# Start-up and early-unit schedule of the DLRM tower kernel: split loading of the first one-hot group, unit order, delayed sums, and rebuild waits

A Trainium2 kernel in raw Bass, reviewed for correctness before it was run.

## The reference

~~~python
import numpy as np
import jax
import jax.numpy as jnp
def _softmax(x, axis=-1):
    return jax.nn.softmax(x, axis=axis)
def _gelu(x):
    return jax.nn.gelu(x, approximate=True)
def _silu(x):
    return jax.nn.silu(x)
def _sigmoid(x):
    return jax.nn.sigmoid(x)
def _layernorm(x, axis=-1, eps=1e-05):
    m = jnp.mean(x, axis=axis, keepdims=True)
    v = jnp.var(x, axis=axis, keepdims=True)
    return (x - m) / jnp.sqrt(v + eps)
def _scatter_add(tgt, idx, src, axis=0):
    return tgt.at[idx].add(src)
def _segment_sum(src, seg, n):
    return jax.ops.segment_sum(src, seg, n)
kernel_name = 'mk_dlrm_tower_d1_rec_r8_ed173d'
def setup_inputs(seed: int=0):
    np.random.seed(seed)
    _w = jnp.asarray
    def _rec_inputs():
        import jax
        import jax.numpy as jnp
        _tk = jax.random.key(seed)
        dense_ctx = jax.random.normal(jax.random.fold_in(_tk, 190), (512, 16), jnp.float32)
        ids = jnp.stack([jax.random.randint(jax.random.fold_in(_tk, 200 + f), (512,), 0, v, jnp.int32) for f, v in enumerate([12500, 1000, 12500, 1000, 12500, 1000, 1250, 12500, 1250, 1000, 1250, 125000, 12500, 1250, 125000, 12500, 12500, 1000, 1250, 1000, 12500, 1000, 12500, 1000, 1000, 1250, 12500, 1250, 1250, 1000, 125000, 125000, 12500, 12500, 1250, 125000, 125000, 1250, 1000, 1250])], axis=1)
        tbl_0 = 0.05 * jax.random.normal(jax.random.fold_in(_tk, 500 + 0), (12500, 32), jnp.float32)
        tbl_1 = 0.05 * jax.random.normal(jax.random.fold_in(_tk, 500 + 1), (1000, 32), jnp.float32)
        tbl_2 = 0.05 * jax.random.normal(jax.random.fold_in(_tk, 500 + 2), (12500, 32), jnp.float32)
        tbl_3 = 0.05 * jax.random.normal(jax.random.fold_in(_tk, 500 + 3), (1000, 32), jnp.float32)
        tbl_4 = 0.05 * jax.random.normal(jax.random.fold_in(_tk, 500 + 4), (12500, 32), jnp.float32)
        tbl_5 = 0.05 * jax.random.normal(jax.random.fold_in(_tk, 500 + 5), (1000, 32), jnp.float32)
        tbl_6 = 0.05 * jax.random.normal(jax.random.fold_in(_tk, 500 + 6), (1250, 32), jnp.float32)
        tbl_7 = 0.05 * jax.random.normal(jax.random.fold_in(_tk, 500 + 7), (12500, 32), jnp.float32)
        tbl_8 = 0.05 * jax.random.normal(jax.random.fold_in(_tk, 500 + 8), (1250, 32), jnp.float32)
        tbl_9 = 0.05 * jax.random.normal(jax.random.fold_in(_tk, 500 + 9), (1000, 32), jnp.float32)
        tbl_10 = 0.05 * jax.random.normal(jax.random.fold_in(_tk, 500 + 10), (1250, 32), jnp.float32)
        tbl_11 = 0.05 * jax.random.normal(jax.random.fold_in(_tk, 500 + 11), (125000, 32), jnp.float32)
        tbl_12 = 0.05 * jax.random.normal(jax.random.fold_in(_tk, 500 + 12), (12500, 32), jnp.float32)
        tbl_13 = 0.05 * jax.random.normal(jax.random.fold_in(_tk, 500 + 13), (1250, 32), jnp.float32)
        tbl_14 = 0.05 * jax.random.normal(jax.random.fold_in(_tk, 500 + 14), (125000, 32), jnp.float32)
        tbl_15 = 0.05 * jax.random.normal(jax.random.fold_in(_tk, 500 + 15), (12500, 32), jnp.float32)
        tbl_16 = 0.05 * jax.random.normal(jax.random.fold_in(_tk, 500 + 16), (12500, 32), jnp.float32)
        tbl_17 = 0.05 * jax.random.normal(jax.random.fold_in(_tk, 500 + 17), (1000, 32), jnp.float32)
        tbl_18 = 0.05 * jax.random.normal(jax.random.fold_in(_tk, 500 + 18), (1250, 32), jnp.float32)
        tbl_19 = 0.05 * jax.random.normal(jax.random.fold_in(_tk, 500 + 19), (1000, 32), jnp.float32)
        tbl_20 = 0.05 * jax.random.normal(jax.random.fold_in(_tk, 500 + 20), (12500, 32), jnp.float32)
        tbl_21 = 0.05 * jax.random.normal(jax.random.fold_in(_tk, 500 + 21), (1000, 32), jnp.float32)
        tbl_22 = 0.05 * jax.random.normal(jax.random.fold_in(_tk, 500 + 22), (12500, 32), jnp.float32)
        tbl_23 = 0.05 * jax.random.normal(jax.random.fold_in(_tk, 500 + 23), (1000, 32), jnp.float32)
        tbl_24 = 0.05 * jax.random.normal(jax.random.fold_in(_tk, 500 + 24), (1000, 32), jnp.float32)
        tbl_25 = 0.05 * jax.random.normal(jax.random.fold_in(_tk, 500 + 25), (1250, 32), jnp.float32)
        tbl_26 = 0.05 * jax.random.normal(jax.random.fold_in(_tk, 500 + 26), (12500, 32), jnp.float32)
        tbl_27 = 0.05 * jax.random.normal(jax.random.fold_in(_tk, 500 + 27), (1250, 32), jnp.float32)
        tbl_28 = 0.05 * jax.random.normal(jax.random.fold_in(_tk, 500 + 28), (1250, 32), jnp.float32)
        tbl_29 = 0.05 * jax.random.normal(jax.random.fold_in(_tk, 500 + 29), (1000, 32), jnp.float32)
        tbl_30 = 0.05 * jax.random.normal(jax.random.fold_in(_tk, 500 + 30), (125000, 32), jnp.float32)
        tbl_31 = 0.05 * jax.random.normal(jax.random.fold_in(_tk, 500 + 31), (125000, 32), jnp.float32)
        tbl_32 = 0.05 * jax.random.normal(jax.random.fold_in(_tk, 500 + 32), (12500, 32), jnp.float32)
        tbl_33 = 0.05 * jax.random.normal(jax.random.fold_in(_tk, 500 + 33), (12500, 32), jnp.float32)
        tbl_34 = 0.05 * jax.random.normal(jax.random.fold_in(_tk, 500 + 34), (1250, 32), jnp.float32)
        tbl_35 = 0.05 * jax.random.normal(jax.random.fold_in(_tk, 500 + 35), (125000, 32), jnp.float32)
        tbl_36 = 0.05 * jax.random.normal(jax.random.fold_in(_tk, 500 + 36), (125000, 32), jnp.float32)
        tbl_37 = 0.05 * jax.random.normal(jax.random.fold_in(_tk, 500 + 37), (1250, 32), jnp.float32)
        tbl_38 = 0.05 * jax.random.normal(jax.random.fold_in(_tk, 500 + 38), (1000, 32), jnp.float32)
        tbl_39 = 0.05 * jax.random.normal(jax.random.fold_in(_tk, 500 + 39), (1250, 32), jnp.float32)
        _rk = jax.random.fold_in(_tk, 7)
        W_top1 = 0.0354441 * jax.random.normal(jax.random.fold_in(_tk, 801), (796, 512), jnp.float32)
        W_top2 = 0.0441942 * jax.random.normal(jax.random.fold_in(_tk, 802), (512, 256), jnp.float32)
        W_top3 = 0.0625 * jax.random.normal(jax.random.fold_in(_tk, 803), (256, 1), jnp.float32)
        b_top1 = jnp.zeros((512,), jnp.float32)
        b_top2 = jnp.zeros((256,), jnp.float32)
        return (dense_ctx, ids, tbl_0, tbl_1, tbl_2, tbl_3, tbl_4, tbl_5, tbl_6, tbl_7, tbl_8, tbl_9, tbl_10, tbl_11, tbl_12, tbl_13, tbl_14, tbl_15, tbl_16, tbl_17, tbl_18, tbl_19, tbl_20, tbl_21, tbl_22, tbl_23, tbl_24, tbl_25, tbl_26, tbl_27, tbl_28, tbl_29, tbl_30, tbl_31, tbl_32, tbl_33, tbl_34, tbl_35, tbl_36, tbl_37, tbl_38, tbl_39, W_top1, b_top1, W_top2, b_top2, W_top3)
    dense_ctx, ids, tbl_0, tbl_1, tbl_2, tbl_3, tbl_4, tbl_5, tbl_6, tbl_7, tbl_8, tbl_9, tbl_10, tbl_11, tbl_12, tbl_13, tbl_14, tbl_15, tbl_16, tbl_17, tbl_18, tbl_19, tbl_20, tbl_21, tbl_22, tbl_23, tbl_24, tbl_25, tbl_26, tbl_27, tbl_28, tbl_29, tbl_30, tbl_31, tbl_32, tbl_33, tbl_34, tbl_35, tbl_36, tbl_37, tbl_38, tbl_39, W_top1, b_top1, W_top2, b_top2, W_top3 = _rec_inputs()
    def _L0_rec_setup():
        import jax, jax.numpy as jnp
        import numpy as np
        NUM_FIELDS = 40
        EMBED_DIM = 32
        BATCH = 512
        NUM_PAIRS = NUM_FIELDS * (NUM_FIELDS - 1) // 2
        key = jax.random.key(seed)
        k1, k2 = jax.random.split(key)
        inputs = jax.random.normal(k1, (BATCH, NUM_FIELDS, EMBED_DIM), dtype=jnp.float32)
        std = (2.0 / (EMBED_DIM + EMBED_DIM)) ** 0.5
        bilinear_matrices = jax.random.normal(k2, (NUM_PAIRS, EMBED_DIM, EMBED_DIM), dtype=jnp.float32) * std
        return {'inputs': inputs, 'bilinear_matrices': bilinear_matrices}
    _L0_rec_all = _L0_rec_setup()
    _L0_rec_in = {k: v for k, v in _L0_rec_all.items() if k in ('bilinear_matrices',)}
    del _L0_rec_all
    return {'dense_ctx': dense_ctx, 'ids': ids, 'tbl_0': tbl_0, 'tbl_1': tbl_1, 'tbl_2': tbl_2, 'tbl_3': tbl_3, 'tbl_4': tbl_4, 'tbl_5': tbl_5, 'tbl_6': tbl_6, 'tbl_7': tbl_7, 'tbl_8': tbl_8, 'tbl_9': tbl_9, 'tbl_10': tbl_10, 'tbl_11': tbl_11, 'tbl_12': tbl_12, 'tbl_13': tbl_13, 'tbl_14': tbl_14, 'tbl_15': tbl_15, 'tbl_16': tbl_16, 'tbl_17': tbl_17, 'tbl_18': tbl_18, 'tbl_19': tbl_19, 'tbl_20': tbl_20, 'tbl_21': tbl_21, 'tbl_22': tbl_22, 'tbl_23': tbl_23, 'tbl_24': tbl_24, 'tbl_25': tbl_25, 'tbl_26': tbl_26, 'tbl_27': tbl_27, 'tbl_28': tbl_28, 'tbl_29': tbl_29, 'tbl_30': tbl_30, 'tbl_31': tbl_31, 'tbl_32': tbl_32, 'tbl_33': tbl_33, 'tbl_34': tbl_34, 'tbl_35': tbl_35, 'tbl_36': tbl_36, 'tbl_37': tbl_37, 'tbl_38': tbl_38, 'tbl_39': tbl_39, 'W_top1': W_top1, 'b_top1': b_top1, 'W_top2': W_top2, 'b_top2': b_top2, 'W_top3': W_top3, 'L0_rec_bilinear_matrices': _L0_rec_in['bilinear_matrices']}
def reference(dense_ctx, ids, tbl_0, tbl_1, tbl_2, tbl_3, tbl_4, tbl_5, tbl_6, tbl_7, tbl_8, tbl_9, tbl_10, tbl_11, tbl_12, tbl_13, tbl_14, tbl_15, tbl_16, tbl_17, tbl_18, tbl_19, tbl_20, tbl_21, tbl_22, tbl_23, tbl_24, tbl_25, tbl_26, tbl_27, tbl_28, tbl_29, tbl_30, tbl_31, tbl_32, tbl_33, tbl_34, tbl_35, tbl_36, tbl_37, tbl_38, tbl_39, W_top1, b_top1, W_top2, b_top2, W_top3, L0_rec_bilinear_matrices):
    import jax
    import jax.numpy as jnp
    def _L0_rec_ref(inputs, bilinear_matrices):
        import jax, jax.numpy as jnp
        import numpy as np
        NUM_FIELDS = 40
        EMBED_DIM = 32
        BATCH = 512
        NUM_PAIRS = NUM_FIELDS * (NUM_FIELDS - 1) // 2
        num_fields = inputs.shape[1]
        iidx, jidx = jnp.triu_indices(num_fields, k=1)
        xi = inputs[:, iidx, :]
        xj = inputs[:, jidx, :]
        out = jnp.einsum('bpd,pde,bpe->bp', xi, bilinear_matrices, xj)
        return out
    e = jnp.stack([tbl_0[ids[:, 0]], tbl_1[ids[:, 1]], tbl_2[ids[:, 2]], tbl_3[ids[:, 3]], tbl_4[ids[:, 4]], tbl_5[ids[:, 5]], tbl_6[ids[:, 6]], tbl_7[ids[:, 7]], tbl_8[ids[:, 8]], tbl_9[ids[:, 9]], tbl_10[ids[:, 10]], tbl_11[ids[:, 11]], tbl_12[ids[:, 12]], tbl_13[ids[:, 13]], tbl_14[ids[:, 14]], tbl_15[ids[:, 15]], tbl_16[ids[:, 16]], tbl_17[ids[:, 17]], tbl_18[ids[:, 18]], tbl_19[ids[:, 19]], tbl_20[ids[:, 20]], tbl_21[ids[:, 21]], tbl_22[ids[:, 22]], tbl_23[ids[:, 23]], tbl_24[ids[:, 24]], tbl_25[ids[:, 25]], tbl_26[ids[:, 26]], tbl_27[ids[:, 27]], tbl_28[ids[:, 28]], tbl_29[ids[:, 29]], tbl_30[ids[:, 30]], tbl_31[ids[:, 31]], tbl_32[ids[:, 32]], tbl_33[ids[:, 33]], tbl_34[ids[:, 34]], tbl_35[ids[:, 35]], tbl_36[ids[:, 36]], tbl_37[ids[:, 37]], tbl_38[ids[:, 38]], tbl_39[ids[:, 39]]], axis=1)
    z = _L0_rec_ref(e, L0_rec_bilinear_matrices)
    z = z.reshape(z.shape[0], -1)
    h = jnp.concatenate([z, dense_ctx], axis=1)
    h = jnp.maximum(h @ W_top1 + b_top1, 0.0)
    h = jnp.maximum(h @ W_top2 + b_top2, 0.0)
    y = h @ W_top3
    return y
_drawn_inputs = setup_inputs
def setup_inputs(seed=0):
    import zlib
    import numpy as np
    out = dict(_drawn_inputs(seed))
    spreads = {'b_top1': (0.0, 0.1), 'b_top2': (0.0, 0.1)}
    factors = {'tbl_0': 3.545,
     'tbl_1': 3.496,
     'tbl_2': 3.452,
     'tbl_3': 2.998,
     'tbl_4': 3.186,
     'tbl_5': 3.057,
     'tbl_6': 3.445,
     'tbl_7': 3.457,
     'tbl_8': 2.914,
     'tbl_9': 3.097,
     'tbl_10': 3.108,
     'tbl_11': 3.366,
     'tbl_12': 2.848,
     'tbl_13': 3.184,
     'tbl_14': 3.05,
     'tbl_15': 3.273,
     'tbl_16': 3.224,
     'tbl_17': 3.118,
     'tbl_18': 3.545,
     'tbl_19': 3.353,
     'tbl_20': 2.893,
     'tbl_21': 3.4,
     'tbl_22': 3.086,
     'tbl_23': 3.026,
     'tbl_24': 3.35,
     'tbl_25': 3.405,
     'tbl_26': 3.024,
     'tbl_27': 3.334,
     'tbl_28': 3.02,
     'tbl_29': 3.127,
     'tbl_30': 3.025,
     'tbl_31': 2.921,
     'tbl_32': 3.287,
     'tbl_33': 3.074,
     'tbl_34': 3.175,
     'tbl_35': 3.076,
     'tbl_36': 3.409,
     'tbl_37': 3.197,
     'tbl_38': 3.402,
     'tbl_39': 3.211}
    for name, (base, spread) in spreads.items():
        noise = np.random.default_rng([zlib.crc32(name.encode()), seed]).standard_normal(out[name].shape)
        drawn = base * np.exp(spread * noise) if base else spread * noise
        out[name] = jnp.asarray(drawn.astype(out[name].dtype))
    for name, factor in factors.items():
        out[name] = (out[name] * factor).astype(out[name].dtype)
    return out
~~~

## The kernel before

This version passed the check below.

~~~python
from contextlib import ExitStack
import numpy as np
import concourse.bass as bass
from concourse import mybir
F32 = mybir.dt.float32
I32 = mybir.dt.int32
I16 = mybir.dt.int16
U16 = mybir.dt.uint16
U8 = mybir.dt.uint8
BF16 = mybir.dt.bfloat16
ALU = mybir.AluOpType
ACT = mybir.ActivationFunctionType
P = 128
BATCH, FIELDS, DIM, DENSE = 512, 40, 32, 16
BT = BATCH // P
G = P // DIM
GROUPS = FIELDS // G
COUPLES = GROUPS // 2
SPLIT = (5, 0)
UNITS = GROUPS * GROUPS // 2 - 1
PER_BLOCK = DIM // G
BLOCKS = -(-UNITS // PER_BLOCK)
FIRST_UNITS = UNITS - (BLOCKS - 1) * PER_BLOCK
N1, N2 = 512, 256
M1, M2 = N1 // P, N2 // P
FIELD = [
    [1, 3, 5, 9], [17, 19, 21, 23], [0, 2, 4, 7], [6, 8, 10, 13], [12, 15, 16, 20],
    [18, 25, 27, 28], [22, 26, 32, 33], [11, 14, 30, 31], [35, 36, 24, 29], [38, 34, 37, 39],
]
HOT_POS = [0, 1, 3, 5]
HOT_ROWS = [8, 8, 10, 10]
HOTS = len(HOT_POS)
MAX_ROWS = max(HOT_ROWS)
ROUND = [(o, r) for o in range(HOTS) for r in range(HOT_ROWS[o])]
GATHER_POS = [t for t in range(GROUPS) if t not in HOT_POS]
GATHERS = len(GATHER_POS)
CHUNKS = BATCH // DIM
UNIT = []
for c in range(COUPLES):
    UNIT += [(t, u) for t in (2 * c, 2 * c + 1) for u in range(2 * c) if (t, u) != SPLIT]
    UNIT += [(2 * c, 2 * c), (2 * c + 1, 2 * c + 1)]
FREE_ROW = [1, 0, 1, 2, 3]
STARS = [
    [None, "a0 a2 a3 b0", "a0 a3 b0 b1", "a0 b0 b1 b2", "a0 b1 b2 b3", "a0 a1 b2 b3", "a0 a1 a2 b3", "a0 a1 a2 a3"],
    ["a1 a2 a3 b0", None, "a1 a3 b0 b1", "a1 b0 b1 b2", "a1 b1 b2 b3", "a0 a1 b2 b3", "a0 a1 a2 b3", "a0 a1 a2 a3"],
    ["a1 a2 a3 b0", "a2 a3 b0 b1", None, "a2 b0 b1 b2", "a2 b1 b2 b3", "a0 a2 b2 b3", "a0 a1 a2 b3", "a0 a1 a2 a3"],
    ["a3 b0 b1 b2", "a0 a3 b0 b1", "a0 a1 a3 b0", None, "a3 b1 b2 b3", "a2 a3 b2 b3", "a1 a2 a3 b3", "a0 a1 a2 a3"],
]
MIX_RING = 2
def leaves(g, s):
    star = STARS[FREE_ROW[g // 2]][G * (g % 2) + s]
    return star and [(g - g % 2 + "ab".index(v[0]), int(v[1])) for v in star.split()]
def mix_row(g, s):
    free = FREE_ROW[g // 2]
    return s - (s > free) if g % 2 == 0 else s
def mix_slot(g, s):
    return GROUPS + 3 * (g % (2 * MIX_RING)) + mix_row(g, s)
def partner(t, u, s):
    if t != u:
        return t
    if t % 2 == 0 and s == FREE_ROW[t // 2]:
        return SPLIT[0] if t > 0 else t
    if t % 2 == 1 and s == G - 1:
        return t ^ 1
    return mix_slot(t, s)
def moving(t, u, s):
    return SPLIT[1] if t == u and 0 < t and t % 2 == 0 and s == FREE_ROW[t // 2] else u
def place(t, u, s):
    return s ^ int(partner(t, u, s & ~1) > partner(t, u, s | 1))
def mix_pieces(g):
    pieces = []
    for s in range(G):
        if leaves(g, s) is None or (g % 2 == 1 and s == G - 1):
            continue
        for jj, (source, q) in enumerate(leaves(g, s)):
            if jj > 0 and pieces[-1][2] == source and pieces[-1][3] + pieces[-1][4] == q:
                pieces[-1][4] += 1
            else:
                pieces.append([mix_slot(g, s), jj, source, q, 1])
    return pieces
HEAD_AFTER = 2
REST_AFTER = 4
MATS_EARLY = 4
W1_EARLY = 5
Y_SLOTS = 3
PROD_UNITS = 4
LAG = 2
WARM = 14
HOT_RING = 6
UPPER_LEAD = 2
BY_SCALAR = {14: 0, 33: 1}
ONES_RING = 2
EARLY_UNIT = {31: 0, 34: 1}
PIECE_RING = 2
HOT_BANK = [(0, 1), (2, 3), (4, 5), (6, 7)]
MAT_CHUNKS = [2, 2, 4, 4, 6, 6, 8, 8, 9]
MAT0 = [sum(MAT_CHUNKS[:c]) for c in range(len(MAT_CHUNKS) + 1)]
SEL_COLS = DIM - G
L1_HALF = BATCH // 2
L1_STEP = [(b, m) for b in range(1, BLOCKS - 1) for m in range(M1)]
LATE_SLOT = [(2 * UNITS - 3 + n) % Y_SLOTS for n in range(Y_SLOTS)]
LATE_BANK = [2 * LATE_SLOT[1], 2 * LATE_SLOT[1] + 1, 2 * LATE_SLOT[0], 2 * LATE_SLOT[0] + 1]
L2_BANK = [2 * LATE_SLOT[2], 2 * LATE_SLOT[2] + 1]
QUARTERS = 4
AFTER = {
    "l1": sorted([*range(11, UNITS), 45, 48]),
    "turn": [1, 8, 17, 23, 31, 39],
}
def place_of(k):
    if k < FIRST_UNITS:
        return 0, k
    b, r = divmod(k - FIRST_UNITS, PER_BLOCK)
    return b + 1, r
def last_unit(b):
    return FIRST_UNITS + b * PER_BLOCK - 1
def schedule():
    steps = []
    for k in range(UNITS + LAG):
        if k < UNITS:
            steps.append(("unit", k))
        if k >= LAG:
            steps.append(("sum", k - LAG))
            b, r = place_of(k - LAG)
            if k - LAG == last_unit(b):
                steps.append(("z", b))
        steps += [("l1", n) for n, after in enumerate(AFTER["l1"]) if after == k]
    return steps
def picked(o):
    return sum(HOT_ROWS[:o + 1])
def first_round(o):
    return sum(HOT_ROWS[:o])
def bass_dlrm_tower(nc, ids, rows, hot_ids, numbers, negatives, hot_tables, dense, mats, w1, b1, w2, b2, w3, select, out):
    steps = schedule()
    def x_there(engine, t):
        if t in HOT_POS:
            engine.wait_ge(x_out, 2 * HOT_POS.index(t) + 2)
        else:
            engine.wait_ge(turned, GATHER_POS.index(t) + 1)
    vector_rounds = [j for j in range(len(ROUND)) if j not in BY_SCALAR]
    scalar_rounds = [j for j in range(len(ROUND)) if j in BY_SCALAR]
    with ExitStack() as ctx:
        def sb(name, shape, dt=F32):
            return ctx.enter_context(nc.sbuf_tensor(name, shape, dt))
        def ps(name, shape, dt=F32):
            return ctx.enter_context(nc.psum_tensor(name, shape, dt))
        def sem(name):
            return ctx.enter_context(nc.semaphore(name))
        ids_sb = sb("ids_sb", [P, 2, GATHERS * CHUNKS], I32)
        row = sb("row", [P, GATHERS * CHUNKS], I32)
        x_rows = sb("x_rows", [P, GATHERS, CHUNKS, DIM])
        xt = sb("xt", [P, GROUPS + 3 * 2 * MIX_RING, BATCH])
        m_sb = sb("m_sb", [P, UNITS, P])
        prod = sb("prod", [P, PROD_UNITS, G, BATCH])
        z_t = sb("z_t", [P, BLOCKS, BATCH])
        y = sb("y", [P, P])
        w2_sb = sb("w2_sb", [P, M1, N2])
        w3_sb = sb("w3_sb", [P, M2, DIM])
        b1_sb = sb("b1_sb", [P, M1])
        b2_sb = sb("b2_sb", [P, M2])
        sel = sb("sel", [P, SEL_COLS + DIM])
        hot_id = sb("hot_id", [P, HOTS, G * BATCH], I16)
        number = sb("number", [P, HOTS, MAX_ROWS])
        negative = sb("negative", [P, len(BY_SCALAR) + 1])
        hot = sb("hot", [P, HOT_RING, G, BATCH], BF16)
        table = sb("table", [P, HOTS, G, MAX_ROWS * DIM])
        plane = sb("plane", [P, PIECE_RING, 2, G, MAX_ROWS * DIM], BF16)
        layer_cols = hot_id[:].rearrange("p o c -> p (o c)").bitcast(F32)
        h1 = layer_cols[:, 0:M1 * BATCH].rearrange("p (m b) -> p m b", m=M1)
        h2 = layer_cols[:, M1 * BATCH:(M1 + M2) * BATCH].rearrange("p (c b) -> p c b", c=M2)
        weight_cols = table[:].rearrange("p o f c -> p (o f c)")
        w1_sb = weight_cols[:, 0:BLOCKS * N1].rearrange("p (b n) -> p b n", b=BLOCKS)
        hot_cols = hot[:].rearrange("p n f c -> p (n f c)").bitcast(F32)
        plane_cols = plane[:].rearrange("p n s f c -> p (n s f c)").bitcast(F32)
        row_cols = x_rows[:].rearrange("p g c d -> p (g c d)")
        part_sb = [None, None, hot_cols[:, 0:M1 * BATCH], hot_cols[:, M1 * BATCH:2 * M1 * BATCH], plane_cols[:, 0:M1 * BATCH],
                   row_cols[:, 0:M1 * BATCH]]
        part_free = [None, None, None, None, None, 4]
        def ones(j):
            if j in BY_SCALAR:
                n = 2 * (scalar_rounds.index(j) % ONES_RING)
                return z_t[:, 1 + n:3 + n, :].rearrange("p b c -> p (b c)").bitcast(BF16).rearrange(
                    "p (f c) -> p f c", f=G)
            return hot[:, vector_rounds.index(j) % HOT_RING, :, :]
        def upper(words):
            return words.bitcast(BF16).rearrange("p f (c two) -> p f c two", two=2)[:, :, :, 1]
        def low_byte(words, n):
            return words.bitcast(U8).rearrange("p f (c four) -> p f c four", four=4)[:, :, :, n]
        def halves(words, dt):
            return words.bitcast(dt).rearrange("p (b two) -> p b two", two=2)
        y_ps = ps("y_ps", [P, 2 * Y_SLOTS, BATCH])
        z_ps = ps("z_ps", [P, BATCH])
        t_ps = ps("t_ps", [P, BATCH])
        def hot_bank(o, which):
            n = HOT_BANK[o][which]
            return y_ps[:, n, :] if n < 2 * Y_SLOTS else (z_ps[:] if n == 2 * Y_SLOTS else t_ps[:])
        ids_in = sem("ids_in")
        cleared = sem("cleared")
        ones_half = sem("ones_half")
        ones_done = sem("ones_done")
        row_done = sem("row_done")
        number_in = sem("number_in")
        negative_in = sem("negative_in")
        hot_id_in = [sem(f"hot_id_in{o}") for o in range(HOTS)]
        table_in = [sem(f"table_in{o}") for o in range(HOTS)]
        sel_in = sem("sel_in")
        w1_in = sem("w1_in")
        w1_rest_in = sem("w1_rest_in")
        head_in = sem("head_in")
        w2_in = sem("w2_in")
        gathered = [sem(f"gathered{g}") for g in range(GATHERS)]
        mats_in = [sem(f"mats_in{c}") for c in range(len(MAT_CHUNKS))]
        plane_done = [sem(f"plane_done{o}") for o in range(HOTS)]
        hot_done = sem("hot_done")
        hot_used = sem("hot_used")
        turned = sem("turned")
        mixed = [sem(f"mixed{g}") for g in range(GROUPS)]
        part_done = sem("part_done")
        joined = sem("joined")
        x_out = sem("x_out")
        t_out = sem("t_out")
        y_done = sem("y_done")
        prod_done = sem("prod_done")
        sum_done = sem("sum_done")
        z_out = sem("z_out")
        spread = sem("spread")
        z_last = sem("z_last")
        l1_done = sem("l1_done")
        l1_added = sem("l1_added")
        l1_out = sem("l1_out")
        l2_done = sem("l2_done")
        l2_out = sem("l2_out")
        l3_done = sem("l3_done")
        y_out = sem("y_out")
        stored = sem("stored")
        block = ctx.enter_context(nc.Block())
        @block.gpsimd
        def _(pool):
            pool.wait_ge(ids_in, 16)
            nc.gpsimd.tensor_tensor(row[:], ids_sb[:, 0, :], ids_sb[:, 1, :], ALU.add).then_inc(row_done, 1)
            pool.wait_ge(row_done, 1)
            for g in range(GATHERS):
                for c in range(CHUNKS):
                    n = g * CHUNKS + c
                    pool.indirect_dma_start(out=x_rows[:, g, c, :], out_offset=None, in_=rows,
                                            in_offset=bass.IndirectOffsetOnAxis(ap=row[:, n:n + 1], axis=0)
                                            ).then_inc(gathered[g], 16)
            for n, (b, m) in enumerate(L1_STEP):
                if b > 1:
                    pool.wait_ge(t_out, n + 1)
                    if b > 2:
                        pool.wait_ge(joined, L1_STEP.index((b - 1, m)) - M1 + 1)
                    nc.gpsimd.tensor_tensor(h1[:, m, :], part_sb[b][:, m * BATCH:(m + 1) * BATCH], h1[:, m, :],
                                            ALU.add).then_inc(joined, 1)
        @block.sync
        def _(sp):
            def load_mats(c):
                sp.dma_start(m_sb[:, MAT0[c]:MAT0[c + 1], :], mats[:, MAT0[c]:MAT0[c + 1], :]).then_inc(mats_in[c], 16)
            def load_hot_ids(o):
                sp.dma_start(hot_id[:, o, :], hot_ids[:, o, :]).then_inc(hot_id_in[o], 16)
            def load_tables(o):
                cols = slice(0, HOT_ROWS[o] * DIM)
                sp.dma_start(table[:, o, :, cols], hot_tables[:, o, :, cols]).then_inc(table_in[o], 16)
            sp.dma_start(ids_sb[:], ids).then_inc(ids_in, 16)
            load_hot_ids(0)
            load_tables(0)
            load_hot_ids(1)
            load_tables(1)
            load_hot_ids(2)
            load_tables(2)
            load_hot_ids(3)
            load_tables(3)
            for c in range(MATS_EARLY):
                load_mats(c)
            sp.dma_start(b1_sb[:], b1).then_inc(head_in, 16)
            sp.dma_start(b2_sb[:], b2).then_inc(head_in, 16)
            sp.dma_start(w3_sb[:], w3).then_inc(head_in, 16)
            for g in range(GROUPS):
                if g == HEAD_AFTER:
                    sp.dma_start(w1_sb[:, 0:W1_EARLY, :], w1[:, 0:W1_EARLY, :]).then_inc(w1_in, 16)
                if g == REST_AFTER:
                    for c in range(MATS_EARLY, len(MAT_CHUNKS)):
                        load_mats(c)
                    sp.wait_ge(hot_used, len(ROUND))
                    sp.dma_start(w1_sb[:, W1_EARLY:, :], w1[:, W1_EARLY:, :]).then_inc(w1_rest_in, 16)
                    sp.dma_start(w2_sb[:], w2).then_inc(w2_in, 16)
                if g >= 2 * MIX_RING:
                    sp.wait_ge(prod_done, 2 * UNIT.index((g - 2 * MIX_RING, g - 2 * MIX_RING)) + 2)
                x_there(sp, g)
                x_there(sp, g ^ 1)
                for slot, jj, source, q, n in mix_pieces(g):
                    sp.dma_start(xt[jj * DIM:(jj + n) * DIM, slot, :],
                                 xt[q * DIM:(q + n) * DIM, source, :]).then_inc(mixed[g], 16)
            sp.wait_ge(y_out, 1)
            sp.dma_start(out.rearrange("(q b) o -> q (b o)", q=QUARTERS), y[0:P:DIM, :]).then_inc(stored, 16)
            sp.wait_ge(stored, 16)
        @block.scalar
        def _(act):
            act.dma_start(number[:], numbers).then_inc(number_in, 16)
            act.dma_start(negative[:], negatives).then_inc(negative_in, 16)
            act.dma_start(sel[:], select).then_inc(sel_in, 16)
            def make_planes(o):
                pieces = 2 if o == 0 else 1
                n = HOT_ROWS[o] * DIM // pieces
                act.wait_ge(table_in[o], 16)
                if o >= PIECE_RING:
                    act.wait_ge(hot_used, picked(o - PIECE_RING))
                for piece in range(pieces):
                    cols = slice(piece * n, (piece + 1) * n)
                    for byte in (1, 0):
                        nc.scalar.activation(plane[:, o % PIECE_RING, byte, :, cols], low_byte(table[:, o, :, :], byte)[:, :, cols],
                                             ACT.Copy, scale=256.0 if byte else 1.0).then_inc(plane_done[o], 1)
            def make_ones(j):
                o, r = ROUND[j]
                n = scalar_rounds.index(j)
                act.wait_ge(hot_id_in[o], 16)
                act.wait_ge(negative_in, 16)
                columns = ones(j).rearrange("p f b -> p (f b)")
                nc.scalar.activation(columns, hot_id[:, o, :], ACT.Abs, bias=negative[:, n:n + 1]).then_inc(ones_half, 1)
                act.wait_ge(ones_half, n + 1)
                nc.scalar.activation(columns, columns, ACT.Relu, bias=negative[:, len(BY_SCALAR):],
                                     scale=-1.0).then_inc(ones_done, 1)
            def rebuild(o):
                words = xt[:, HOT_POS[o], :]
                act.wait_ge(hot_used, picked(o))
                nc.scalar.activation(halves(words, BF16)[:, :, 1], hot_bank(o, 0), ACT.Copy).then_inc(x_out, 1)
                nc.scalar.activation(halves(words, U16)[:, :, 0], hot_bank(o, 1), ACT.Copy).then_inc(x_out, 1)
            make_planes(0)
            make_planes(1)
            make_ones(scalar_rounds[0])
            rebuild(0)
            make_planes(2)
            rebuild(1)
            make_planes(3)
            make_ones(scalar_rounds[1])
            rebuild(2)
            rebuild(3)
            for what, k in steps:
                if what == "l1" and k % 2 == 1:
                    b, m = L1_STEP[k // 2]
                    act.wait_ge(part_done, k // 2 + 1)
                    if b == 1:
                        if m == 0:
                            act.wait_ge(head_in, 16 * 3)
                        nc.scalar.activation(h1[:, m, :], t_ps[:], ACT.Identity, bias=b1_sb[:, m:m + 1]).then_inc(t_out, 1)
                    else:
                        if m == 0 and part_free[b]:
                            act.wait_ge(turned, part_free[b])
                        nc.scalar.activation(part_sb[b][:, m * BATCH:(m + 1) * BATCH], t_ps[:], ACT.Copy).then_inc(t_out, 1)
                if what == "z" and k < BLOCKS - 1:
                    act.wait_ge(sum_done, last_unit(k) + 1)
                    nc.scalar.activation(z_t[:, k, :], z_ps[:], ACT.Copy).then_inc(z_out, 1)
                    if k == 0:
                        act.wait_ge(z_out, 1)
                        for q in range(G):
                            for s in range(G):
                                if s != q:
                                    act.dma_start(z_t[q * DIM + s * G:q * DIM + (s + 1) * G, 0, :],
                                                  z_t[s * DIM + s * G:s * DIM + (s + 1) * G, 0, :]).then_inc(spread, 16)
                            act.dma_start(z_t[q * DIM + DENSE:(q + 1) * DIM, 0, :], dense).then_inc(spread, 16)
            for m in range(M1):
                act.wait_ge(l1_added, m + 1)
                nc.scalar.activation(h1[:, m, :], h1[:, m, :], ACT.Relu).then_inc(l1_out, 1)
            for c in range(M2):
                act.wait_ge(l2_done, c + 1)
                nc.scalar.activation(h2[:, c, :], y_ps[:, L2_BANK[c], :], ACT.Relu,
                                     bias=b2_sb[:, c:c + 1]).then_inc(l2_out, 1)
            act.wait_ge(l3_done, 1)
            nc.scalar.activation(y[:], t_ps[:, 0:P], ACT.Copy).then_inc(y_out, 1)
        @block.vector
        def _(dve):
            nc.vector.memset(prod[:, 0, 0, :], 0.0).then_inc(cleared, 1)
            dve.wait_ge(number_in, 16)
            for k in range(len(ROUND)):
                o, r = ROUND[k]
                if r == 0:
                    dve.wait_ge(hot_id_in[o], 16)
                if k not in BY_SCALAR:
                    n = vector_rounds.index(k)
                    if n >= HOT_RING:
                        dve.wait_ge(hot_used, vector_rounds[n - HOT_RING] + 1)
                    nc.vector.tensor_scalar(ones(k).rearrange("p f b -> p (f b)"), hot_id[:, o, :],
                                            number[:, o, r:r + 1], None, ALU.is_equal).then_inc(hot_done, 1)
            for k in range(UNITS):
                for g in [g for g, before in enumerate(AFTER["turn"]) if before == k]:
                    t = GATHER_POS[g]
                    dve.wait_ge(gathered[g], 16 * CHUNKS)
                    nc.vector.transpose(xt[:, t, :], x_rows[:, g, :, :].rearrange("p c d -> p (c d)")).then_inc(turned, 1)
                t, u = UNIT[k]
                if u != t and all(v == w or v != t for v, w in UNIT[:k]):
                    x_there(dve, t)
                if u == t:
                    dve.wait_ge(mixed[t], 16 * len(mix_pieces(t)))
                    x_there(dve, t ^ 1)
                    if t % 2 == 0 and t > 0:
                        x_there(dve, SPLIT[0])
                    pairs = [sorted(partner(t, u, s) for s in (2 * half, 2 * half + 1)) for half in range(2)]
                    partners = [xt[:, low:high + 1:high - low, :] for low, high in pairs]
                else:
                    partners = [xt[:, t, :].unsqueeze(1).to_broadcast([P, 2, BATCH])] * 2
                for half in range(2):
                    slot = (2 * k + half) % Y_SLOTS
                    dve.wait_ge(y_done, 2 * k + half + 1)
                    if half == 0 and k >= PROD_UNITS:
                        dve.wait_ge(sum_done, k - PROD_UNITS + 1)
                    nc.vector.tensor_tensor(prod[:, k % PROD_UNITS, 2 * half:2 * half + 2, :],
                                            y_ps[:, 2 * slot:2 * slot + 2, :], partners[half],
                                            ALU.mult).then_inc(prod_done, 1)
            dve.wait_ge(sum_done, UNITS)
            nc.vector.tensor_copy(z_t[:, BLOCKS - 1, :], z_ps[:]).then_inc(z_last, 1)
            for m in range(M1):
                dve.wait_ge(joined, L1_STEP.index((BLOCKS - 2, m)) - M1 + 1)
                dve.wait_ge(l1_done, m + 1)
                nc.vector.tensor_tensor(h1[:, m, :], y_ps[:, LATE_BANK[m], :], h1[:, m, :], ALU.add).then_inc(l1_added, 1)
        @block.tensor
        def _(pe):
            chunks_seen = 0
            def by_columns(bank, weights, columns, start, stop):
                for q in range(G):
                    last = nc.tensor.matmul(bank[q * DIM:(q + 1) * DIM, :], weights[:, q * DIM:(q + 1) * DIM], columns,
                                            start=start, stop=stop, skip_group_check=True)
                return last
            def first_block():
                pe.wait_ge(spread, 16 * G * G)
                for m in range(M1):
                    rows = slice(m * DIM, (m + 1) * DIM)
                    nc.tensor.matmul(y_ps[:, LATE_BANK[m], :], w1_sb[rows, 0, m * P:(m + 1) * P], z_t[rows, 0, :],
                                     start=True, stop=False, skip_group_check=True)
            def first_steps(k):
                nonlocal chunks_seen
                t, u = UNIT[k]
                if MAT0[chunks_seen] <= k:
                    pe.wait_ge(mats_in[chunks_seen], 16)
                    chunks_seen += 1
                if all(w != u for _, w in UNIT[:k]):
                    x_there(pe, u)
                for s in range(G):
                    half = 2 * k + s // 2
                    slot = half % Y_SLOTS
                    if s % 2 == 0 and half >= Y_SLOTS:
                        pe.wait_ge(prod_done, half - Y_SLOTS + 1)
                    elif s % 2 == 0:
                        pe.wait_ge(x_out, 2 * half + 2)
                    rows = slice(s * DIM, (s + 1) * DIM)
                    last = nc.tensor.matmul(y_ps[:, 2 * slot + place(t, u, s) % 2, :], m_sb[rows, k, :], xt[rows, moving(t, u, s), :],
                                            start=True, stop=True)
                    if s % 2 == 1:
                        last.then_inc(y_done, 1)
            pe.wait_ge(cleared, 1)
            zeros = prod[:, 0, 0, :].bitcast(BF16)
            for _ in range(WARM):
                nc.tensor.matmul(y_ps[:, 0, :], zeros[:, BATCH:BATCH + P], zeros[:, 0:BATCH], start=True, stop=True)
            def pick(j, piece, bank, first, last):
                o, r = ROUND[j]
                for f in range(G):
                    done = nc.tensor.matmul(bank[f * DIM:(f + 1) * DIM, :], piece[:, f, r * DIM:(r + 1) * DIM], ones(j)[:, f, :],
                                            start=first, stop=last, skip_group_check=True)
                return done
            for j in range(len(ROUND) + UPPER_LEAD):
                if j in EARLY_UNIT:
                    first_steps(EARLY_UNIT[j])
                if j < len(ROUND):
                    o, r = ROUND[j]
                    if j in BY_SCALAR:
                        pe.wait_ge(ones_done, scalar_rounds.index(j) + 1)
                    else:
                        pe.wait_ge(hot_done, vector_rounds.index(j) + 1)
                    if r == 0:
                        pe.wait_ge(table_in[o], 16)
                    pick(j, upper(table[:, o, :, :]), hot_bank(o, 0), r == 0, r == HOT_ROWS[o] - 1)
                if j >= UPPER_LEAD:
                    o, r = ROUND[j - UPPER_LEAD]
                    if r == 0:
                        pe.wait_ge(plane_done[o], 2)
                    if o == 0 and r == HOT_ROWS[0] // 2:
                        pe.wait_ge(plane_done[o], 4)
                    pick(j - UPPER_LEAD, plane[:, o % PIECE_RING, 1, :, :], hot_bank(o, 1), r == 0, False)
                    pick(j - UPPER_LEAD, plane[:, o % PIECE_RING, 0, :, :], hot_bank(o, 1), False,
                         r == HOT_ROWS[o] - 1).then_inc(hot_used, 1)
            for what, k in steps:
                if what == "l1":
                    n, half = divmod(k, 2)
                    b, m = L1_STEP[n]
                    if half == 0:
                        if n == 0:
                            pe.wait_ge(w1_in, 16)
                            pe.wait_ge(x_out, 2 * HOTS)
                        else:
                            pe.wait_ge(t_out, n)
                        if (b, m) == (W1_EARLY, 0):
                            pe.wait_ge(w1_rest_in, 16)
                        pe.wait_ge(z_out, b + 1)
                    part = slice(half * L1_HALF, (half + 1) * L1_HALF)
                    last = by_columns(t_ps[:, part], w1_sb[:, b, m * P:(m + 1) * P], z_t[:, b, part], True, True)
                    if half == 1:
                        last.then_inc(part_done, 1)
                if what == "unit":
                    if k not in EARLY_UNIT.values():
                        first_steps(k)
                if what == "sum":
                    b, r = place_of(k)
                    first = r == 0
                    if k == 0:
                        pe.wait_ge(sel_in, 16)
                        pe.wait_ge(x_out, 2 * HOTS)
                    if r == 0 and b >= 1:
                        pe.wait_ge(z_out, b)
                    pe.wait_ge(prod_done, 2 * k + 2)
                    for s in range(G):
                        spot = s if b == 0 else r
                        window = sel[:, SEL_COLS - G * spot:SEL_COLS - G * spot + DIM]
                        last = nc.tensor.matmul(z_ps[s * DIM:(s + 1) * DIM, :], window, prod[:, k % PROD_UNITS, place(*UNIT[k], s), :],
                                                start=first, stop=(k == last_unit(b)), skip_group_check=True)
                    last.then_inc(sum_done, 1)
            first_block()
            pe.wait_ge(z_last, 1)
            for m in range(M1):
                by_columns(y_ps[:, LATE_BANK[m], :], w1_sb[:, BLOCKS - 1, m * P:(m + 1) * P],
                           z_t[:, BLOCKS - 1, :], False, True).then_inc(l1_done, 1)
            pe.wait_ge(w2_in, 16)
            for m in range(M1):
                pe.wait_ge(l1_out, m + 1)
                for c in range(M2):
                    last = by_columns(y_ps[:, L2_BANK[c], :], w2_sb[:, m, c * P:(c + 1) * P], h1[:, m, :],
                                      m == 0, m == M1 - 1)
                    if m == M1 - 1:
                        last.then_inc(l2_done, 1)
            pe.wait_ge(t_out, len(L1_STEP))
            for c in range(M2):
                pe.wait_ge(l2_out, c + 1)
                for q in range(QUARTERS):
                    last = nc.tensor.matmul(t_ps[q * DIM:(q + 1) * DIM, 0:P], w3_sb[:, c, :], h2[:, c, q * P:(q + 1) * P],
                                            start=(c == 0), stop=(c == M2 - 1), skip_group_check=True)
            last.then_inc(l3_done, 1)
def pair_index(i, j):
    return i * FIELDS - i * (i + 1) // 2 + j - i - 1
def kernel(**inputs):
    import concourse.bacc as bacc
    from concourse.bass_utils import run_bass_kernel_spmd
    a = {k: np.asarray(v) for k, v in inputs.items()}
    pairs = a["L0_rec_bilinear_matrices"]
    w_top1 = a["W_top1"]
    mats = np.zeros((G, DIM, UNITS, G, DIM), pairs.dtype)
    w1 = np.zeros((BLOCKS, P, N1), w_top1.dtype)
    for k, (t, u) in enumerate(UNIT):
        b, r = place_of(k)
        for s in range(G):
            v, row = moving(t, u, s), partner(t, u, s)
            if t != u or v != u:
                ends = [(row, jj) for jj in range(G)]
            else:
                ends = leaves(t, s) or []
            for jj, (w, q) in enumerate(ends):
                i, j = FIELD[v][s], FIELD[w][q]
                mats[s, :, k, jj, :] = pairs[pair_index(i, j)] if i < j else pairs[pair_index(j, i)].T
                if b == 0:
                    w1[0, G * s + jj::DIM] = w_top1[pair_index(min(i, j), max(i, j))]
                else:
                    w1[b, DIM * s + G * r + jj] = w_top1[pair_index(min(i, j), max(i, j))]
    for q in range(DENSE):
        w1[0, DENSE + q::DIM] = w_top1[FIELDS * (FIELDS - 1) // 2 + q]
    w3 = np.zeros((P, M2, DIM), a["W_top3"].dtype)
    w3[:, :, 0] = a["W_top3"].reshape(M2, P).T
    select = np.zeros((P, SEL_COLS + DIM), np.float32)
    for p in range(P):
        select[p, SEL_COLS + p // DIM] = 1.0
    ids = np.ascontiguousarray(a["ids"])
    lower = ids.view(np.int16).reshape(BATCH, FIELDS, 2)[:, :, 0]
    gather_fields = [f for t in GATHER_POS for f in FIELD[t]]
    by_chunk = ids[:, gather_fields].reshape(CHUNKS, DIM, GATHERS, G)
    sizes = [len(a[f"tbl_{f}"]) for f in gather_fields]
    starts = np.array([sum(sizes[:n]) for n in range(len(sizes))], np.int32).reshape(GATHERS, G)
    first_rows = np.broadcast_to(starts.T[:, None, :, None], (G, DIM, GATHERS, CHUNKS))
    hot_fields = [f for p in HOT_POS for f in FIELD[p]]
    numbers = np.zeros((P, HOTS, MAX_ROWS), np.float32)
    for o in range(HOTS):
        n = HOT_ROWS[o]
        numbers[:, o, :n] = np.arange(P * n).reshape(P, n)
    negatives = np.ones((P, len(BY_SCALAR) + 1), np.float32)
    for n, j in enumerate(sorted(BY_SCALAR)):
        o, r = ROUND[j]
        negatives[:, n] = -(np.arange(P) * HOT_ROWS[o] + r)
    hot_tables = np.zeros((P, HOTS, G, MAX_ROWS, DIM), np.float32)
    for o, t in enumerate(HOT_POS):
        for f in range(G):
            rows = a[f"tbl_{FIELD[t][f]}"]
            padded = np.zeros((P * HOT_ROWS[o], DIM), rows.dtype)
            padded[:len(rows)] = rows
            hot_tables[:, o, f, :HOT_ROWS[o]] = padded.reshape(P, HOT_ROWS[o], DIM)
    arrays = {
        "ids": np.stack([by_chunk.transpose(3, 1, 2, 0), first_rows]).reshape(2, P, GATHERS * CHUNKS).transpose(1, 0, 2),
        "rows": np.concatenate([a[f"tbl_{f}"] for f in gather_fields]),
        "hot_ids": np.broadcast_to(lower[:, hot_fields].T.reshape(1, HOTS, G * BATCH), (P, HOTS, G * BATCH)),
        "numbers": numbers,
        "negatives": negatives,
        "hot_tables": hot_tables.reshape(P, HOTS, G, MAX_ROWS * DIM),
        "dense": a["dense_ctx"].T,
        "mats": mats.reshape(P, UNITS, P),
        "w1": w1.transpose(1, 0, 2),
        "b1": a["b_top1"].reshape(M1, P).T,
        "w2": a["W_top2"].reshape(M1, P, N2).transpose(1, 0, 2),
        "b2": a["b_top2"].reshape(M2, P).T,
        "w3": w3,
        "select": select,
    }
    arrays = {k: np.ascontiguousarray(v) for k, v in arrays.items()}
    nc = bacc.Bacc("TRN2", target_bir_lowering=False, num_devices=1)
    dram = {k: nc.dram_tensor(k, v.shape, mybir.dt.from_np(v.dtype), kind="ExternalInput").ap() for k, v in arrays.items()}
    out = nc.dram_tensor("out", (BATCH, 1), F32, kind="ExternalOutput").ap()
    bass_dlrm_tower(nc, out=out, **dram)
    r = run_bass_kernel_spmd(nc, [arrays], core_ids=[0])
    return r.results[0]["out"]
~~~

## The change

The change shortens the start of the kernel. The ids and table of the first one-hot group arrive in halves on separate semaphores, and the first three one-hot rounds are built half by half, so VectorE, ScalarE and TensorE can begin sooner. The upper half of each rebuilt group is copied out as soon as its own picks are finished, while the lower picks still run. A third unit is issued inside the pick loop, the first sums move back to make room for it, and couple 2 handles position 5 before position 4 so that the gather of position 4 has more time.

~~~diff
--- before.py
+++ after.py
@@ -30,15 +30,19 @@
 HOT_POS = [0, 1, 3, 5]
 HOT_ROWS = [8, 8, 10, 10]
 HOTS = len(HOT_POS)
 MAX_ROWS = max(HOT_ROWS)
+HALF_IDS = G * BATCH // 2
+HALF_ROWS = HOT_ROWS[0] // 2
+SPLIT_ROUNDS = 3
 ROUND = [(o, r) for o in range(HOTS) for r in range(HOT_ROWS[o])]
 GATHER_POS = [t for t in range(GROUPS) if t not in HOT_POS]
 GATHERS = len(GATHER_POS)
 CHUNKS = BATCH // DIM
+PICKED_FIRST = {2: (5, 4)}
 UNIT = []
 for c in range(COUPLES):
-    UNIT += [(t, u) for t in (2 * c, 2 * c + 1) for u in range(2 * c) if (t, u) != SPLIT]
+    UNIT += [(t, u) for t in PICKED_FIRST.get(c, (2 * c, 2 * c + 1)) for u in range(2 * c) if (t, u) != SPLIT]
     UNIT += [(2 * c, 2 * c), (2 * c + 1, 2 * c + 1)]
 FREE_ROW = [1, 0, 1, 2, 3]
 STARS = [
     [None, "a0 a2 a3 b0", "a0 a3 b0 b1", "a0 b0 b1 b2", "a0 b1 b2 b3", "a0 a1 b2 b3", "a0 a1 a2 b3", "a0 a1 a2 a3"],
@@ -84,14 +88,15 @@
 W1_EARLY = 5
 Y_SLOTS = 3
 PROD_UNITS = 4
 LAG = 2
-WARM = 14
+WARM = 12
 HOT_RING = 6
 UPPER_LEAD = 2
 BY_SCALAR = {14: 0, 33: 1}
 ONES_RING = 2
-EARLY_UNIT = {31: 0, 34: 1}
+EARLY_UNIT = {31: 0, 34: 1, 36: 2}
+LATE_SUMS = {2: [], 3: [0], 4: [1, 2]}
 PIECE_RING = 2
 HOT_BANK = [(0, 1), (2, 3), (4, 5), (6, 7)]
 MAT_CHUNKS = [2, 2, 4, 4, 6, 6, 8, 8, 9]
 MAT0 = [sum(MAT_CHUNKS[:c]) for c in range(len(MAT_CHUNKS) + 1)]
@@ -103,9 +108,9 @@
 L2_BANK = [2 * LATE_SLOT[2], 2 * LATE_SLOT[2] + 1]
 QUARTERS = 4
 AFTER = {
     "l1": sorted([*range(11, UNITS), 45, 48]),
-    "turn": [1, 8, 17, 23, 31, 39],
+    "turn": [1, 10, 17, 23, 31, 39],
 }
 def place_of(k):
     if k < FIRST_UNITS:
         return 0, k
@@ -117,12 +122,12 @@
     steps = []
     for k in range(UNITS + LAG):
         if k < UNITS:
             steps.append(("unit", k))
-        if k >= LAG:
-            steps.append(("sum", k - LAG))
-            b, r = place_of(k - LAG)
-            if k - LAG == last_unit(b):
+        for summed in LATE_SUMS.get(k, [k - LAG] if k >= LAG else []):
+            steps.append(("sum", summed))
+            b, r = place_of(summed)
+            if summed == last_unit(b):
                 steps.append(("z", b))
         steps += [("l1", n) for n, after in enumerate(AFTER["l1"]) if after == k]
     return steps
 def picked(o):
@@ -199,10 +204,12 @@
         ones_done = sem("ones_done")
         row_done = sem("row_done")
         number_in = sem("number_in")
         negative_in = sem("negative_in")
-        hot_id_in = [sem(f"hot_id_in{o}") for o in range(HOTS)]
-        table_in = [sem(f"table_in{o}") for o in range(HOTS)]
+        first_ids_in = [sem(f"first_ids_in{half}") for half in range(2)]
+        first_table_in = [sem(f"first_table_in{half}") for half in range(2)]
+        hot_id_in = [None] + [sem(f"hot_id_in{o}") for o in range(1, HOTS)]
+        table_in = [None] + [sem(f"table_in{o}") for o in range(1, HOTS)]
         sel_in = sem("sel_in")
         w1_in = sem("w1_in")
         w1_rest_in = sem("w1_rest_in")
         head_in = sem("head_in")
@@ -259,11 +266,17 @@
                 sp.dma_start(hot_id[:, o, :], hot_ids[:, o, :]).then_inc(hot_id_in[o], 16)
             def load_tables(o):
                 cols = slice(0, HOT_ROWS[o] * DIM)
                 sp.dma_start(table[:, o, :, cols], hot_tables[:, o, :, cols]).then_inc(table_in[o], 16)
+            def load_first_group():
+                for half in range(2):
+                    cols = slice(half * HALF_IDS, (half + 1) * HALF_IDS)
+                    sp.dma_start(hot_id[:, 0, cols], hot_ids[:, 0, cols]).then_inc(first_ids_in[half], 16)
+                for half in range(2):
+                    cols = slice(half * HALF_ROWS * DIM, (half + 1) * HALF_ROWS * DIM)
+                    sp.dma_start(table[:, 0, :, cols], hot_tables[:, 0, :, cols]).then_inc(first_table_in[half], 16)
             sp.dma_start(ids_sb[:], ids).then_inc(ids_in, 16)
-            load_hot_ids(0)
-            load_tables(0)
+            load_first_group()
             load_hot_ids(1)
             load_tables(1)
             load_hot_ids(2)
             load_tables(2)
@@ -300,12 +313,12 @@
             act.dma_start(sel[:], select).then_inc(sel_in, 16)
             def make_planes(o):
                 pieces = 2 if o == 0 else 1
                 n = HOT_ROWS[o] * DIM // pieces
-                act.wait_ge(table_in[o], 16)
                 if o >= PIECE_RING:
                     act.wait_ge(hot_used, picked(o - PIECE_RING))
                 for piece in range(pieces):
+                    act.wait_ge(first_table_in[piece] if o == 0 else table_in[o], 16)
                     cols = slice(piece * n, (piece + 1) * n)
                     for byte in (1, 0):
                         nc.scalar.activation(plane[:, o % PIECE_RING, byte, :, cols], low_byte(table[:, o, :, :], byte)[:, :, cols],
                                              ACT.Copy, scale=256.0 if byte else 1.0).then_inc(plane_done[o], 1)
@@ -320,10 +333,11 @@
                 nc.scalar.activation(columns, columns, ACT.Relu, bias=negative[:, len(BY_SCALAR):],
                                      scale=-1.0).then_inc(ones_done, 1)
             def rebuild(o):
                 words = xt[:, HOT_POS[o], :]
+                act.wait_ge(hot_used, picked(o) - UPPER_LEAD)
+                nc.scalar.activation(halves(words, BF16)[:, :, 1], hot_bank(o, 0), ACT.Copy).then_inc(x_out, 1)
                 act.wait_ge(hot_used, picked(o))
-                nc.scalar.activation(halves(words, BF16)[:, :, 1], hot_bank(o, 0), ACT.Copy).then_inc(x_out, 1)
                 nc.scalar.activation(halves(words, U16)[:, :, 0], hot_bank(o, 1), ACT.Copy).then_inc(x_out, 1)
             make_planes(0)
             make_planes(1)
             make_ones(scalar_rounds[0])
@@ -369,9 +383,17 @@
         @block.vector
         def _(dve):
             nc.vector.memset(prod[:, 0, 0, :], 0.0).then_inc(cleared, 1)
             dve.wait_ge(number_in, 16)
-            for k in range(len(ROUND)):
+            for half in range(2):
+                dve.wait_ge(first_ids_in[half], 16)
+                cols = slice(half * HALF_IDS, (half + 1) * HALF_IDS)
+                for k in range(SPLIT_ROUNDS):
+                    made = nc.vector.tensor_scalar(ones(k).rearrange("p f b -> p (f b)")[:, cols], hot_id[:, 0, cols],
+                                                   number[:, 0, k:k + 1], None, ALU.is_equal)
+                    if half == 1:
+                        made.then_inc(hot_done, 1)
+            for k in range(SPLIT_ROUNDS, len(ROUND)):
                 o, r = ROUND[k]
                 if r == 0:
                     dve.wait_ge(hot_id_in[o], 16)
                 if k not in BY_SCALAR:
@@ -463,9 +485,11 @@
                     if j in BY_SCALAR:
                         pe.wait_ge(ones_done, scalar_rounds.index(j) + 1)
                     else:
                         pe.wait_ge(hot_done, vector_rounds.index(j) + 1)
-                    if r == 0:
+                    if o == 0 and r % HALF_ROWS == 0:
+                        pe.wait_ge(first_table_in[r // HALF_ROWS], 16)
+                    if o > 0 and r == 0:
                         pe.wait_ge(table_in[o], 16)
                     pick(j, upper(table[:, o, :, :]), hot_bank(o, 0), r == 0, r == HOT_ROWS[o] - 1)
                 if j >= UPPER_LEAD:
                     o, r = ROUND[j - UPPER_LEAD]
~~~

## The check

The check is the build for the chip, then a run in the instruction-level simulator with its race detector on. The run must end, and the outputs must be finite and agree with the reference within bounds. The ways it can end:

A. it passes
B. a data race: two accesses to the same memory (SBUF, PSUM or DRAM) that nothing orders, a PSUM bank conflict among them
C. a semaphore race: a wait that different increments can meet, or an increment or clear that is not ordered with a wait and can change what the wait sees
D. deadlock or hang: instructions wait on each other for ever, whether the build finds the cycle, the simulator stops, or the run times out
E. NaN or inf turns up in an output or on the way
F. wrong values: finite, but they differ from the reference by more than the check allows
G. a read of memory that was never written or still holds another tile's data, or an access out of bounds
H. the build refuses the kernel: no space, an operand or instruction that the hardware rules do not allow, or a check of the builder such as low-precision accumulation
I. the chip stops the program with an error

## The review, before the run

**Early PSUM read in `rebuild`.** This place deserves the least trust. The first copy now waits for `picked(o) - UPPER_LEAD`. Iteration j issues upper pick j, then lower pick j-2, and the increment sits on the last lower matmul, so `hot_used` is j-1 after iteration j. The value `picked(o)-2` therefore follows iteration `picked(o)-1`, which contains the last upper pick of group o. For o=0 it is 6 after j=7; for o=3 it is 34 after j=35. Matmuls complete in program order, as the Trainium skill page on TensorE states. The lower picks still running write `hot_bank(o, 1)`, a different bank (z_ps against t_ps for o=3). Every consumer waits for an even `x_out`, so it also waits for the second copy.

**Unit 2 at j=36.** `range(len(ROUND) + UPPER_LEAD)` reaches 37, so the step is emitted, and it is skipped later through `EARLY_UNIT.values()`. Its halves 4 and 5 use slots 1 and 2 (banks 2 to 5) and wait for `prod_done` 2 and 3.
- Those products need VectorE units 0 and 1: `mixed[0]`, `mixed[1]`, `gathered[0]` and `y_done` up to 3.
- The mixes need only `x_out >= 4`, reached after `hot_used` 16. The gathers need only `ids_in` and `row_done`.
- The last VectorE round waits for `hot_used >= 29`, already met. Nothing on the path needs the increments to 35 or 36 that follow on TensorE, so there is no cycle.
- The lower picks still open are in t_ps, away from these banks. `mats_in[1]` is among the early loads.

**Delayed sums.** The order is 0 after unit 3, 1 and 2 after unit 4, 3 after unit 5, each sum exactly once. Unit 3 needs `prod_done` 5 (unit 2) and unit 4 needs 7 (unit 3); VectorE units 0 to 3 need no sum. Unit 5 needs 9, hence VectorE unit 4, hence `sum_done >= 1`, already issued. Sum 1 waits for `z_out >= 1`, and ScalarE supplies it from sum 0 alone. The `prod` ring of four stays protected.

**Split first group.** Each half has its own semaphore, so no increment of one DMA can satisfy the wait of another. `HALF_IDS` is 1024 of 2048 columns. `HALF_ROWS` is 4, or 128 of 256 loaded columns.
- TensorE waits at r=0 and r=4, matching columns 0–127 and 128–255. `make_planes(0)` waits per piece over the same columns.
- `hot_id_in[0]` and `table_in[0]` are None and never used: scalar rounds 14 and 33 belong to groups 1 and 3, and the VectorE loop from k=3 first has r==0 at k=8.
- The half-0 `tensor_scalar` calls carry no increment. The half-1 call for the same k does, later on the same in-order queue. The existing counting waits on `hot_done` already depend on in-order completion.
- Rounds 3 to 7 read whole rows after both id waits. `hot_done` still reaches k+1 after round k.
- The strided column split of `table` resembles the earlier `plane` split, where TensorE read one piece while ScalarE wrote the other.

**Aliased memory.** `w1_sb` blocks 0–4 cover tables 0 and 1; their DMA follows `x_out >= 4`, hence `hot_used >= 16`. `h1` covers `hot_id` groups 0 and 1 and is written after every pick.

**Unit order.** Units 8–16 become (5,1), (5,2), (5,3), (4,0)…(4,3), (4,4), (5,5). Diagonal indices do not move, so the mix-ring waits hold. VectorE turns position 4 before unit 10, and its first use is unit 11. TensorE needs it at unit 15, and SP issues all remaining matrices before it waits for `turned >= 2`. The host builds `mats` and `w1` from the same `UNIT`, so layout and values follow.

**Other.** `WARM` only changes the count of zero matmuls; there are two extra semaphores.

Chances: A 93%, B 3%, C 0.5%, D 1.5%, E 0.3%, F 0.8%, G 0.4%, H 0.4%, I 0.1%.

Forecast: A.

## The result

The version passed the check. It also gave the right result on a Trainium2 chip.

## An earlier try

An earlier version of this change failed with a semaphore race:

~~~text
SemaphoreRace: DVE (I-650) waits for semaphore $107 hot_id_in0 >= 16, which can be met by SP (I-390) (incremented it to 16) and also by SP (I-391) (incremented it to 32): on hardware the wait may pass after either.
~~~

From that version to this one:

~~~diff
--- before.py
+++ after.py
@@ -205,8 +205,10 @@
         row_done = sem("row_done")
         number_in = sem("number_in")
         negative_in = sem("negative_in")
-        hot_id_in = [sem(f"hot_id_in{o}") for o in range(HOTS)]
-        table_in = [sem(f"table_in{o}") for o in range(HOTS)]
+        first_ids_in = [sem(f"first_ids_in{half}") for half in range(2)]
+        first_table_in = [sem(f"first_table_in{half}") for half in range(2)]
+        hot_id_in = [None] + [sem(f"hot_id_in{o}") for o in range(1, HOTS)]
+        table_in = [None] + [sem(f"table_in{o}") for o in range(1, HOTS)]
         sel_in = sem("sel_in")
         w1_in = sem("w1_in")
         w1_rest_in = sem("w1_rest_in")
@@ -268,10 +270,10 @@
             def load_first_group():
                 for half in range(2):
                     cols = slice(half * HALF_IDS, (half + 1) * HALF_IDS)
-                    sp.dma_start(hot_id[:, 0, cols], hot_ids[:, 0, cols]).then_inc(hot_id_in[0], 16)
+                    sp.dma_start(hot_id[:, 0, cols], hot_ids[:, 0, cols]).then_inc(first_ids_in[half], 16)
                 for half in range(2):
                     cols = slice(half * HALF_ROWS * DIM, (half + 1) * HALF_ROWS * DIM)
-                    sp.dma_start(table[:, 0, :, cols], hot_tables[:, 0, :, cols]).then_inc(table_in[0], 16)
+                    sp.dma_start(table[:, 0, :, cols], hot_tables[:, 0, :, cols]).then_inc(first_table_in[half], 16)
             sp.dma_start(ids_sb[:], ids).then_inc(ids_in, 16)
             load_first_group()
             load_hot_ids(1)
@@ -315,7 +317,7 @@
                 if o >= PIECE_RING:
                     act.wait_ge(hot_used, picked(o - PIECE_RING))
                 for piece in range(pieces):
-                    act.wait_ge(table_in[o], 16 * (piece + 1))
+                    act.wait_ge(first_table_in[piece] if o == 0 else table_in[o], 16)
                     cols = slice(piece * n, (piece + 1) * n)
                     for byte in (1, 0):
                         nc.scalar.activation(plane[:, o % PIECE_RING, byte, :, cols], low_byte(table[:, o, :, :], byte)[:, :, cols],
@@ -383,7 +385,7 @@
             nc.vector.memset(prod[:, 0, 0, :], 0.0).then_inc(cleared, 1)
             dve.wait_ge(number_in, 16)
             for half in range(2):
-                dve.wait_ge(hot_id_in[0], 16 * (half + 1))
+                dve.wait_ge(first_ids_in[half], 16)
                 cols = slice(half * HALF_IDS, (half + 1) * HALF_IDS)
                 for k in range(SPLIT_ROUNDS):
                     made = nc.vector.tensor_scalar(ones(k).rearrange("p f b -> p (f b)")[:, cols], hot_id[:, 0, cols],
@@ -484,10 +486,10 @@
                         pe.wait_ge(ones_done, scalar_rounds.index(j) + 1)
                     else:
                         pe.wait_ge(hot_done, vector_rounds.index(j) + 1)
-                    if r == 0:
+                    if o == 0 and r % HALF_ROWS == 0:
+                        pe.wait_ge(first_table_in[r // HALF_ROWS], 16)
+                    if o > 0 and r == 0:
                         pe.wait_ge(table_in[o], 16)
-                    if o == 0 and r == HALF_ROWS:
-                        pe.wait_ge(table_in[0], 32)
                     pick(j, upper(table[:, o, :, :]), hot_bank(o, 0), r == 0, r == HOT_ROWS[o] - 1)
                 if j >= UPPER_LEAD:
                     o, r = ROUND[j - UPPER_LEAD]
~~~

## Why

**The split load of group 0 is where an earlier try decides.** That try raised one semaphore, `hot_id_in[0]`, from both half loads, and VectorE waited for `16 * (half + 1)`. The check refused the first wait: `>= 16` "can be met by SP (I-390)" and "also by SP (I-391)". A count of 16 did not say which half had landed.

In this version each DMA has its own semaphore: `.then_inc(first_ids_in[half], 16)` and `.then_inc(first_table_in[half], 16)`. Each wait for 16 is now the full count of one DMA. `table_in[0]` had the same shape in the earlier try, waited on at 16 and 32. The message names only `hot_id_in0`, so no run shows `table_in[0]` failing alone. Other semaphores that several DMAs raise, such as `head_in` with `16 * 3`, are waited on only at their full total.

The ranges match the waits. `HALF_ROWS` is 4, so each table half is 128 columns. `make_planes(0)` cuts at `n` = 128, and TensorE waits again when `r % HALF_ROWS == 0`, at r = 0 and r = 4.

**One-hot count.** The half-0 comparisons carry no increment. Each half-1 comparison comes later on the same in-order queue and raises `hot_done`, so the count is 3 after the split rounds. Incrementing in both halves would have let TensorE read half-built columns (not run).

**Early copy in `rebuild`.** Iteration j issues upper pick j, then lower pick j-2, which raises `hot_used` to j-1. The value `picked(o) - UPPER_LEAD` therefore follows the last upper pick of group o. The lower picks still open write `hot_bank(o, 1)`, another bank. A wait one lower could have passed before the last upper pick (not run). Consumers wait for even values of `x_out`, so a half-rebuilt tile is never used.

**Unit 2 at j = 36.** Its halves 4 and 5 wait for `prod_done` 2 and 3. Those products need the mixes of positions 0 and 1, the first transpose and `y_done` up to 3. The first half of unit 1, which raises `y_done` to 3, was issued at j = 34. None of this needs `hot_used` 35 or 36, which TensorE raises only afterwards.

**Delayed sums.** `LATE_SUMS` issues sum 0 after unit 3 and sums 1 and 2 after unit 4; the default resumes with sum 3 after unit 5. Half 11 (unit 5) waits for `prod_done` 9, which is VectorE unit 4, which waits for `sum_done` 1. Sum 0 already stands earlier in TensorE's code. Had it been placed behind unit 5, TensorE would wait at unit 5 for VectorE, and VectorE for a sum later in TensorE's code: a deadlock (not run).

**Unit order and transposes.** Couple 2 now runs (5,1), (5,2), (5,3) as units 8 to 10 and (4,0) as unit 11. VectorE transposes position 4 before unit 10. With the old unit order and this later transpose, VectorE would wait for `turned` 2 at unit 8, ahead of its own transpose (not run). The host fills `mats` and `w1` from the same `UNIT`, so the operands follow.

**Not settled.** No run leaves out one of these waits or shifts one of these numbers. The pass shows that together they satisfy this check; the earlier try shows only that the two half loads of ids could not share `hot_id_in[0]` with a wait at 16. Nothing printed gives the time saved.

## On a chip

The version also gave the right result on a Trainium2 chip, so the simulator pass does not stand alone, though one correct result does not cover every order in which DMAs may land. The Trainium skill's page on DMA says that completion increments come from up to 16 engines that finish independently, and that an early completion of a later DMA can fill the count of an earlier one; one semaphore per half closes that case whatever the timing.

## The review in hindsight

The forecast was right. The deciding step for the new loads was "Each half has its own semaphore, so no increment of one DMA can satisfy the wait of another". That is exactly the property the earlier try lacked and was refused for.

Most other steps were worked out with numbers. The review tied `picked(o) - UPPER_LEAD` to iteration `picked(o)-1` and checked 6 after j=7 and 34 after j=35. It followed unit 2's `prod_done` 2 and 3 back to sources that need no later TensorE increment. It counted the delayed sums against the `prod` ring of four, and listed units 8 to 16 against the moved transpose.

For the half-0 comparisons without an increment it leaned on in-order completion, pointing to waits that already relied on it. The pass bears this out, and no real flaw shows.

## What to carry to other kernels

When one load is split into pieces that are consumed separately, give each piece its own semaphore; when several DMAs in flight together raise one semaphore, a wait on a partial count can be met by the wrong one, so check that every wait on such a semaphore is for the full total. When a wait is moved earlier, write down which instruction raises that exact value and what the same engine issued before it. When units or sums are reordered, follow each wait back through the other engines and, where the chain returns to the waiting engine, confirm that the increment it needs there stands earlier in that engine's own code.
